# A change to a kernel

A Trainium2 kernel in raw Bass. Each change is traced through the code before it is run; then its result is given, and at the end why.

## The inputs

The reference program's inputs, by name, type and shape:

~~~text
x: float32 [16, 128, 256]
ctx_2048: float32 [16, 128, 256]
g_xattn: float32 [2]
g_ffn: float32 [2]
L0_xattn_time_decay: float32 [256]
L0_xattn_time_first: float32 [256]
L0_ffn_W_q: float32 [256, 128]
L0_ffn_keys: float32 [2, 64, 64]
L0_ffn_down_embed: float32 [512, 256]
L0_ffn_up_embed: float32 [512, 256]
L0_ffn_gate_w: float32 [256, 1024]
L0_ffn_up_w: float32 [256, 1024]
L0_ffn_down_w: float32 [1024, 256]
L1_xattn_Wq: float32 [256, 256]
L1_xattn_Wg: float32 [256, 256]
L1_xattn_bg: float32 [256]
L1_xattn_Wkv: float32 [512, 256]
L1_xattn_Wo: float32 [256, 256]
L1_ffn_expert_bias: float32 [8]
L1_ffn_gate_w: float32 [8, 256]
L1_ffn_w1: float32 [8, 128, 256]
L1_ffn_w2: float32 [8, 256, 128]
L1_ffn_w3: float32 [8, 128, 256]
L1_ffn_sw1: float32 [128, 256]
L1_ffn_sw2: float32 [256, 128]
L1_ffn_sw3: float32 [128, 256]
~~~

## The kernel

This version passes the check below. Parts that the changes do not touch are left out, as marked.

~~~python
from contextlib import ExitStack
import concourse.bass as bass
from concourse import mybir
ALU = mybir.AluOpType
ACT = mybir.ActivationFunctionType
F32 = mybir.dt.float32
F32R = mybir.dt.float32r
BF16 = mybir.dt.bfloat16
U32 = mybir.dt.uint32
AX_X = mybir.AxisListType.X
P = 128
NSEQ = 16
D = 256
C = D // P
GT = 4
GN = GT * P
NG = NSEQ // GT
NK = 64
TOPK = 8
NEXP = 512
EC = NEXP // P
HEADS = 16
HD = D // HEADS
HC = HEADS // C
KVW = P + HC
IC = 1024 // P
NE = 8
LN_EPS = 1e-5
Z_EPS = 1e-6
U_MOST = 60.0
LOWEST = -3.0e38
BANKS = 6
FIRST_MAINS = 3
GROUPS = [range(FIRST_MAINS), range(FIRST_MAINS, NG)]
TILES = NG * GT
def most_blocks(tiles):
    return (2 * P * tiles + NE * (P - 1)) // P
GROUP_BLOCKS = [most_blocks(len(mains) * GT) for mains in GROUPS]
GROUP_PAIRS = [(n + 1) // 2 for n in GROUP_BLOCKS]
PAIRS = sum(GROUP_PAIRS)
SENDS = 8
RESULTS = 6
ROW = D + 1
OUT_ROWS = 2 * P * TILES
LATER = KVW + TOPK * TOPK + C + (2 + C) * NE + TOPK + C * P + 4 * NK + NE * GT + GT + max(GROUP_BLOCKS) + P + 2 * TILES
PAD = P + 1
MAIN_FIRST = [0, 4, 8, 12]
WKV_FIRST = [0, 8, 4, 12]
MLP_UNITS = IC + EC
LAG = 3
RING = LAG + 1
UP = 2 * D
PEER_UP = D
UPS = IC * UP + EC * PEER_UP
def block_cols(w):
    return PEER_UP if w >= IC else UP
def block_at(w):
    return min(w, IC) * UP + max(w - IC, 0) * PEER_UP
def group_of(main):
    return 0 if main < FIRST_MAINS else 1
def pair_of(n):
    return (0, n) if n < GROUP_PAIRS[0] else (1, n - GROUP_PAIRS[0])
def pair_blocks(n):
    grp, i = pair_of(n)
    return min(2, GROUP_BLOCKS[grp] - 2 * i)
def steps(text):
    out = []
    for item in text.split(","):
        kind, g, *which = item.split()
        out += [(kind, int(g), int(part)) for part in which]
    return out
START = """wkv_in 0 0, setup 0 0, wkv_in 0 1, wkv_in 1 0, wkv_in 0 2, split 0 0, wkv_out 0 0, wkv_in 1 1, wkv_out 0 1, wkv_in 1 2,
    wkv_out 0 2 3, split 0 1, kv 0 0, wkv_out 0 4 5, kv 0 1, wkv_out 1 0, wkv_out 0 6 7, x_stats 0 0, wkv_out 1 1, mlp_in 0 0 1,
    wkv_out 1 2, mlp_in 0 2, wkv_out 1 3 4"""
PLAN = {
# ... lines 76 to 136 left out
LAST = """mlp_out 3 0, attn_in 3 0, shared 0 0 1, shared 1 0, shared 2 0, attn_in 3 1, shared 1 1, shared 2 1,
# ... lines 138 to 142 left out
SCHED = steps(START)
# ... lines 144 to 153 left out
APPLY = {"wkv_in": 1, "route_in": 1, "attn_in": 1, "moe_in": 1, "mlp_in": 0}
TRANSPOSE = {kind: part + 1 for kind, part in APPLY.items()}
DEN_SCALE = {(0, 0): 0, (0, 1): 1, (1, 0): 0, (1, 1): 2}
NORM_ACT = {("wkv_in", 1), ("mlp_in", 0)}
XN_ORDER = {s[:2]: n for n, s in enumerate(s for s in SCHED if APPLY.get(s[0]) == s[2])}
SPLIT_ORDER = {s: n for n, s in enumerate(s for s in XN_ORDER if s[0] == "mlp_in")}
STATS = ("wkv_in", "x_stats", "attn_in", "moe_in")
STATS_ORDER = {s[:2]: n for n, s in enumerate(s for s in SCHED if s[0] in STATS and s[2] == 0)}
XN_COUNT = {s: sum(1 for r, m in XN_ORDER.items() if m <= n and (r in NORM_ACT) == (s in NORM_ACT))
            for s, n in XN_ORDER.items()}
ALL_UNITS = [("mlp", f, u) for f in range(NG) for u in range(MLP_UNITS)]
ROUTE_TURN = {s[1]: n for n, s in enumerate(s for s in SCHED if s[0] == "route" and s[2] == 2)}
HID_TURN = {s: n + 1 for n, s in enumerate(s for s in ALL_UNITS if s[2] >= IC)}
def wkv_seqs(g):
    return [WKV_FIRST[g] + t for t in range(GT)]
def route_seqs(g):
    return [2 * g, 2 * g + 1, 2 * g + 8, 2 * g + 9]
def main_seqs(f):
    return [MAIN_FIRST[f] + t for t in range(GT)]
def build(nc, io):
    with ExitStack() as ctx:
        def sb(name, shape, dt=F32):
            return ctx.enter_context(nc.sbuf_tensor(name, shape, dt))
        def sem(name):
            return ctx.enter_context(nc.semaphore(name))
        ring = [ctx.enter_context(nc.psum_tensor(f"ring{k}", [P, GN], F32)) for k in range(BANKS)]
        acc = [ctx.enter_context(nc.psum_tensor(f"acc{k}", [P, 2, D], F32)) for k in range(2)]
# ... lines 181 to 183 left out
        ident = small[:, 0:P]
# ... lines 185 to 189 left out
        at = [0]
        def const(width):
            at[0] += width
            return later[:, at[0] - width:at[0]]
# ... lines 194 to 209 left out
        with nc.sbuf_tensor("ax_l", [P, C, GN], F32R) as ax_l:
# ... lines 211 to 216 left out
        with nc.sbuf_tensor("qg_h", [P, C, UP], F32R) as qg_h:
# ... lines 218 to 220 left out
        exps_t_h = sb("exps_t_h", [P, GN], F32R)
        exps_t_l = sb("exps_t_l", [P, GN], F32R)
        with nc.sbuf_tensor("qg_l", [P, C, UP], F32R) as qg_l:
            pass
        wqg = sb("wqg", [P, C, 2 * D])
        picks = sb("picks", [P, NG, 4, TOPK + NK], BF16)
        exps = sb("exps", [P, NG, 4, TOPK + NK + 1])
        sel_picks = sb("sel_picks", [P, EC, P], BF16)
        sel_exps = sb("sel_exps", [P, EC + 2, P], F32R)
        picks_t = sb("picks_t", [P, GN], BF16)
        mean_rstd = sb("mean_rstd", [P, NSEQ, 2])
        rstd2 = sb("rstd2", [P, NSEQ])
        shift2 = sb("shift2", [P, NSEQ])
# ... lines 234 to 256 left out
        r_sum = sb("r_sum", [P, 4, TOPK])
# ... lines 258 to 264 left out
        with nc.sbuf_tensor("ax_h", [P, C, GN], F32R) as ax_h:
# ... lines 266 to 307 left out
        with nc.sbuf_tensor("up_h", [P, UPS], F32R) as up_h:
# ... lines 309 to 311 left out
        x_rows = [nc.dram_tensor(f"x_rows{grp}", (n * P, ROW), F32, kind="Internal").ap()
                  for grp, n in enumerate(GROUP_BLOCKS)]
        y_rows = nc.dram_tensor("y_rows", (OUT_ROWS, D), F32, kind="Internal").ap()
# ... lines 315 to 362 left out
        y_ready = sem("y_ready")
        k_ready = sem("k_ready")
        diff_ready = sem("diff_ready")
        exp_ready = sem("exp_ready")
        routes_ready = sem("routes_ready")
        exps_high = sem("exps_high")
        hid_ready = sem("hid_ready")
        down_done = sem("down_done")
        acc_free = sem("acc_free")
        gate_ready = sem("gate_ready")
        chosen_ready = sem("chosen_ready")
        shared_ready = sem("shared_ready")
        slots_ready = sem("slots_ready")
# ... lines 376 to 396 left out
        def block_source(w):
            return io["w_mlp"][w] if w < IC else io["w_peer"][w - IC]
        place = {}
        last_xt_read = {}
        def full(eng, key):
            k, n = place[key]
            eng.wait_ge(bank_full[k], n)
            return ring[k]
        def freed(eng, key):
            k, n = place[key]
            eng.wait_ge(bank_free[k], n)
        def weigh_values(eng, g, c):
            ee_a, v = ee_a_of[g], v_of[g]
            eng.wait_ge(ctx_loaded[g], 16 * C)
            freed(eng, (("wkv_in", g), "T", c))
            va = ee_a[c][:, :, :].rearrange("p s (t j) -> p s t j", t=GT)[:, :, :, 1:]
            return eng.tensor_tensor(va[:, 0], va[:, 1], v[c][:, :].rearrange("p (t j) -> p t j", t=GT), ALU.mult)
        def by_token(words):
            return words.rearrange("p (t j) -> p t j", t=GT)[:, :, 1:]
        def past_of(g, c, s):
            return ee_b_of[g][c][:, s, :].rearrange("p (t j) -> p t j", t=GT)[:, :, 0:P]
        def add_past(eng, g, c, s):
            own = by_token(ee_a_of[g][c][:, s, :])
            return eng.scalar_tensor_tensor(own, own, own_weight[:, c:c + 1], past_of(g, c, s), ALU.mult, ALU.add)
        def last_stats(step, seqs):
            if step in STATS_ORDER:
                return STATS_ORDER[step]
            return max(STATS_ORDER[("x_stats", g)] for g in range(NG) if set(seqs) & set(wkv_seqs(g)))
        def step_seqs(step):
            return (main_seqs(step[1]) if step[0] in ("mlp_in", "attn_in", "moe_in") else
                    route_seqs(step[1]) if step[0] == "route_in" else wkv_seqs(step[1]))
        def shifted(step):
            return any(last_stats(s, step_seqs(s)) == STATS_ORDER[step] or
                       s[0] != "wkv_in" and step[0] == "x_stats" and set(step_seqs(s)) & set(wkv_seqs(step[1]))
                       for s in NORM_ACT)
        def free_sem(key):
            return bank_free[place[key][0]]
        def unit_of(f, u):
            return f * MLP_UNITS + u
        def hidden_made(eng, n):
            kind, f, u = ALL_UNITS[n]
            if ALL_UNITS[n] in HID_TURN:
                eng.wait_ge(hid_ready, HID_TURN[ALL_UNITS[n]])
            else:
                freed(eng, ((kind, f), "B", u))
        def sent(eng, grp):
            for k in range(SENDS):
                done = sum(1 for g in range(GROUPS[grp][-1] + 1) for n in range(2 * GT) if (g * 2 * GT + n) % SENDS == k)
                eng.wait_ge(row_sent[k], 16 * done)
        def y_done(eng, n):
            for k in range(RESULTS):
                blocks = sum(pair_blocks(m) for m in range(k, n, RESULTS))
                if blocks:
                    eng.wait_ge(y_sent[k], 16 * blocks)
        def fetch_tile(eng, t):
            y_done(eng, PAIRS)
            if t >= 2:
                eng.wait_ge(y_added, 1)
            rows = slice(((NG - 1) * GT + t) * 2 * P, ((NG - 1) * GT + t + 1) * 2 * P)
            eng.dma_start(tile_homes[t // 2][:, t % 2, :, :],
                          y_rows[rows].rearrange("(a p) d -> p a d", p=P)).then_inc(tile_back[t], 16)
        def by_seq(words):
            return words.rearrange("p (a j h) -> p a h j", a=2, h=2)
        def halves(words):
            return words.rearrange("p (a h j) -> p a h j", a=2, h=2)
        def load_rows(eng, g, b):
            eng.dma_start(x_nat[:, b:b + 2, :], io["x"][b:b + 2].rearrange("b p d -> p b d")).then_inc(x_loaded[g], 16)
        def xt_wait(eng, n):
            if n > 0:
                k, turn = place[last_xt_read[n - 1]]
                eng.wait_ge(bank_full[k], turn)
# ... lines 468 to 472 left out
        def _(pe):
            uses = [0]
            def open_bank(key):
                k, n = uses[0] % BANKS, uses[0] // BANKS + 1
                uses[0] += 1
                place[key] = (k, n)
                if n > 1:
                    pe.wait_ge(bank_free[k], n - 1)
                return ring[k]
            def close_bank(key, last):
                last.then_inc(bank_full[place[key][0]], 1)
            def transpose_xn(step):
                n = XN_ORDER[step]
                pe.wait_ge(xn_scaled if step in NORM_ACT else xn_ready, XN_COUNT[step])
                for c in range(C):
                    key = (step, "T", c)
                    bank = open_bank(key)
                    for t in range(GT):
                        last = pe.transpose(bank[:, t * P:(t + 1) * P], xn[n % 2][:, t, c * P:(c + 1) * P], ident)
                    close_bank(key, last)
            def three_pass(out, wh, wl, xh, xl, first, final):
                pe.matmul(out, wl, xh, start=first, stop=False, skip_group_check=True)
                pe.matmul(out, wh, xl, start=False, stop=False, skip_group_check=True)
                return pe.matmul(out, wh, xh, start=False, stop=final, skip_group_check=True)
            def block_up(step, name, u, place_of):
                key = (step, name, u)
                bank = open_bank(key)
                first = block_at(u)
                for c in range(C):
                    cols = slice(first + place_of(c) * P, first + (place_of(c) + 1) * P)
                    last = three_pass(bank[:, :], up_h[:, cols], up_l[:, cols], xt_h[:, c, :], xt_l[:, c, :],
                                      c == 0, c == C - 1)
                close_bank(key, last)
                return key
            def down(f, u):
                n = unit_of(f, u)
                if u == 0 and f > 0:
                    pe.wait_ge(acc_free, 2 * f)
                hidden_made(pe, n)
                final = u == MLP_UNITS - 1
                for t in range(GT):
                    tok = slice(t * P, (t + 1) * P)
                    last = pe.matmul(acc[t // 2][:, t % 2, :], act_s[n % RING][:, tok], w_down[:, u, :],
                                     start=u == 0 and t % 2 == 0, stop=final, skip_group_check=True)
                last.then_inc(down_done, 1)
            def shared_down(step, g):
                pe.wait_ge(shared_ready, g + 1)
                for p in range(2):
                    key = (step, "S", p)
                    bank = open_bank(key)
                    for t in range(2):
                        tok = slice((2 * p + t) * P, (2 * p + t + 1) * P)
                        last = pe.matmul(bank[:, t * D:(t + 1) * D], hid_shared[g][:, tok], w_shared_down, start=t == 0,
                                         stop=True, skip_group_check=True)
                    close_bank(key, last)
            def transpose_blocks(n):
                pe.wait_ge(blocks_loaded[n % 4], 16 * (n // 4 + 1))
                key = (("blk", n), "T")
                bank = open_bank(key)
                for c in range(C):
                    for j in range(pair_blocks(n)):
                        last = pe.transpose(bank[:, (c * 2 + j) * P:(c * 2 + j + 1) * P],
                                            x_blocks[n % 4][:, j, c * P:(c + 1) * P], ident)
                close_bank(key, last)
            def block_expert(n, j):
                grp, i = pair_of(n)
                return pe.value_load(block_e[0:1, grp, 2 * i + j:2 * i + j + 1], min_val=0, max_val=NE - 1)
            def block_ups(n, experts):
                freed(pe, (("blk", n), "T"))
                key = (("blk", n), "U")
                bank = open_bank(key)
                for j, e in enumerate(experts):
                    for c in range(C):
                        last = pe.matmul(bank[:, j * 2 * P:(j + 1) * 2 * P], x_block_t[n % 2][:, c, j * P:(j + 1) * P],
                                         up_e[:, bass.ds(e * UP + c * 2 * P, 2 * P)], start=c == 0, stop=c == C - 1)
                close_bank(key, last)
            def transpose_hidden(n):
                freed(pe, (("blk", n), "U"))
                key = (("blk", n), "H")
                bank = open_bank(key)
                for j in range(pair_blocks(n)):
                    last = pe.transpose(bank[:, j * P:(j + 1) * P], hid_blocks[n % 2][:, j * P:(j + 1) * P], ident)
                close_bank(key, last)
            def block_downs(n, experts):
                freed(pe, (("blk", n), "H"))
                key = (("blk", n), "D")
                bank = open_bank(key)
                for j, e in enumerate(experts):
                    last = pe.matmul(bank[:, j * D:(j + 1) * D], hid_block_t[n % 2][:, j * P:(j + 1) * P],
                                     w_down[:, bass.ds(e, 1), :].rearrange("p u d -> p (u d)"), start=True, stop=True)
                close_bank(key, last)
            def spread(step, name, k):
                key = (step, name)
                bank = open_bank(key)
                pe.matmul(bank[:, :], sel_exps[:, k, :], exps_t_l[:, :], start=True, stop=False)
                last = pe.matmul(bank[:, :], sel_exps[:, k, :], exps_t_h[:, :], start=False, stop=True)
                close_bank(key, last)
            pe.wait_ge(small_loaded, 16)
            first_use = set()
            experts = {}
            def once(name, sem, n):
                if name not in first_use:
                    first_use.add(name)
                    pe.wait_ge(sem, n)
            for kind, g, part in SCHED:
# ... lines 578 to 632 left out
                elif kind == "peer_in":
                    rg = MAIN_FIRST[g] // GT
                    once("casts", casts_ready, 1)
                    pe.wait_ge(routes_ready, ROUTE_TURN[rg] + 1)
                    key = (("peer_in", g), "PT")
                    bank = open_bank(key)
                    half_words = bank[0:TOPK + NK, 0:GN // 2].bitcast(BF16)
                    for r in range(4):
                        last = pe.transpose(half_words[:, r * P:(r + 1) * P], picks[:, rg, r, :], identb[:, :])
                    close_bank(key, last)
                    key = (("peer_in", g), "ET")
                    bank = open_bank(key)
                    for r in range(4):
                        last = pe.transpose(bank[0:TOPK + NK + 1, r * P:(r + 1) * P], exps[:, rg, r, :], ident)
                    close_bank(key, last)
                elif kind == "mlp" and part > 0:
                    u = part - 1
                    if u == 0:
                        for c in range(C):
                            freed(pe, (("mlp_in", g), "T", c))
                    if u < MLP_UNITS and g == 0:
                        pe.wait_ge(wsplit_l, u + 1)
                    if IC <= u < MLP_UNITS:
                        e = u - IC
                        block_up(step, "A", u, lambda c: c)
                        if e == 0:
                            freed(pe, (("peer_in", g), "PT"))
                            freed(pe, (("peer_in", g), "ET"))
                            spread(step, "EY", EC)
                        key = (step, "RANK", u)
                        bank = open_bank(key)
                        last = pe.matmul(bank[:, :], sel_picks[:, e, :], picks_t[:, :], start=True, stop=True)
                        close_bank(key, last)
                        spread(step, ("EX", u), e)
                        if u == MLP_UNITS - 1:
                            last_xt_read[SPLIT_ORDER[("mlp_in", g)]] = (step, "A", u)
                            spread(step, "OVER", EC + 1)
                    elif u < IC:
                        for w, name in enumerate("AB"):
                            block_up(step, name, u, lambda c: 2 * c + w)
                    if u >= LAG:
                        down(g, u - LAG)
                elif kind == "attn":
# ... lines 676 to 780 left out
        def _(act):
            def split_high(w):
                first, cols = block_at(w), block_cols(w)
                act.wait_ge(stage_loaded[w % 2], 32 * (w // 2 + 1))
                act.activation(up_h[:, first:first + cols], stage[w % 2][:, 0:cols], ACT.Copy).then_inc(wsplit_h, 1)
            def cast_consts():
                act.wait_ge(later_loaded, 16)
                act.wait_ge(sel_loaded, 48)
                act.activation(key_iota[:, :, :].rearrange("p a b -> p (a b)"), key_iota_f, ACT.Copy)
                act.activation(rank_w[:, :], rank_f, ACT.Copy)
                act.activation(bias_g[:, :], bg_cols, ACT.Copy, scale=0.5)
                act.wait_ge(pool_setup, 1)
                act.activation(identb[:, :], ident, ACT.Copy)
                act.activation(sel_picks[:, :, :].rearrange("k c p -> k (c p)"), sel_picks_f, ACT.Copy)
                act.activation(sel_exps[:, :, :].rearrange("k c p -> k (c p)"), sel_exps_f,
                               ACT.Copy).then_inc(casts_ready, 1)
            load_rows(act, 0, wkv_seqs(0)[2])
            act.dma_start(small[:, :], io["small"]).then_inc(small_loaded, 16)
            act.wait_ge(small_loaded, 16)
            act.activation(gates, gates, ACT.Tanh).then_inc(act_setup, 1)
            act.activation(ew[:, :], td, ACT.Exp).then_inc(act_link, 1)
            act.wait_ge(act_link, 1)
            act.activation(ew[:, :], ew[:, :], ACT.Exp, scale=-1.0).then_inc(act_setup, 1)
            act.wait_ge(dve_setup, 1)
            act.activation(own_weight[:, :], own_weight[:, :], ACT.Exp).then_inc(act_setup, 1)
            for kind, g, part in SCHED:
                step = (kind, g)
                ee_a, ee_b = ee_a_of[g], ee_b_of[g]
                if kind == "wkv_out":
                    for c in range(C):
                        if DEN_SCALE.get((g, c)) == part:
                            act.wait_ge(scanned, C * g + c + 1)
                            den = by_token(ee_a[c][:, 1, :])
                            act.activation(den, den, ACT.Copy, scale=own_weight[:, c:c + 1]).then_inc(den_scaled, 1)
                if APPLY.get(kind) == part and step in NORM_ACT:
                    n = XN_ORDER[step]
# ... lines 817 to 829 left out
                elif kind == "wkv_in" and part == 2:
# ... lines 831 to 835 left out
                    for c in range(C):
                        bank = full(act, (step, "T", c))
                        act.activation(by_token(ee_a[c][:, 1, :]), bank[:, :].rearrange("p (t s) -> p t s", t=GT), ACT.Exp,
                                       bias=bias_a[:, c:c + 1]).then_inc(free_sem((step, "T", c)), 1)
                elif kind == "wkv_out" and part in (2, 4):
                    c = part // 2 - 1
                    act.wait_ge(scanned, C * g + c + 1)
                    own = by_token(ee_a[c][:, 0, :])
                    act.activation(own, own, ACT.Copy, scale=own_weight[:, c:c + 1]).then_inc(own_scaled, 1)
                elif kind == "kv" and part < GT:
                    t = part
# ... lines 847 to 853 left out
                    act.activation(v_x[n % 2][:, :, 0:P], bank[:, D:].rearrange("p (c m) -> p c m", c=C),
                                   ACT.Copy).then_inc(free_sem((step, "K", t)), 1)
                elif kind == "split":
                    split_high(part)
                elif kind == "casts" and part == 0:
                    cast_consts()
                elif kind == "route_in" and part == 2:
                    for c in range(C):
                        bank = full(act, (step, "T", c))
                        act.activation(rx_of[g][c], bank[:, :], ACT.Copy).then_inc(free_sem((step, "T", c)), 1)
                elif kind == "route" and part == 0:
                    bank = full(act, (step, "Q"))
                    if g > 1:
                        act.wait_ge(routes_ready, ROUTE_TURN[g - 2] + 1)
                    act.activation(logits_of[g % 2][:, :, :].rearrange("p a b -> p (a b)"), bank[:, :], ACT.Copy).then_inc(free_sem((step, "Q")), 1)
                elif kind == "route" and part == 1:
                    bank = full(act, (step, "R"))
                    act.activation(logits_of[g % 2][:, :, :].rearrange("p a b -> p (a b)"), bank[:, :],
                                   ACT.Copy).then_inc(free_sem((step, "R")), 1)
                elif kind == "route" and part == 4:
                    act.wait_ge(diff_ready, ROUTE_TURN[g] + 1)
                    act.activation(pair_d[:, :, :], pair_d[:, :, :], ACT.Exp)
                    act.activation(exps[:, g, :, 0:TOPK + NK], exps[:, g, :, 0:TOPK + NK], ACT.Exp).then_inc(exp_ready, 1)
                elif kind == "mlp_in" and part == 2:
                    xt_wait(act, SPLIT_ORDER[step])
                    for c in range(C):
                        bank = full(act, (step, "T", c))
                        act.activation(xt_h[:, c, :], bank[:, :], ACT.Copy).then_inc(high_ready, 1)
                elif kind == "qg":
                    act.wait_ge(attn_loaded, 32)
                    full(act, (("kv", NG - 1), "K", GT - 1))
                    act.activation(qg_h[:, part, :], wqg[:, part, :], ACT.Copy).then_inc(qg_high, 1)
                elif kind == "attn_in" and part == 2:
                    for c in range(C):
                        bank = full(act, (step, "T", c))
                        act.activation(ax_h[:, c, :], bank[:, :], ACT.Copy).then_inc(attn_high, 1)
                elif kind == "moe_in" and part == 2:
                    for c in range(C):
                        bank = full(act, (step, "T", c))
                        act.activation(xt_f[:, c, :], bank[:, :], ACT.Copy).then_inc(free_sem((step, "T", c)), 1)
                elif kind == "attn" and part < 2:
                    c = part
# ... lines 896 to 900 left out
                    act.activation(er_s[:, 0, :], bank[:, :], ACT.Exp)
                    act.activation(er_s[:, 1, :], bank[:, :], ACT.Relu).then_inc(free_sem((step, "Q", c)), 1)
                elif kind == "attn" and part < 4:
                    c = part - 2
# ... lines 905 to 908 left out
                    act.activation(gate_t[:, c, :], bank[:, :], ACT.Tanh, bias=bias_g[:, c:c + 1],
                                   scale=0.5).then_inc(free_sem((step, "G", c)), 1)
                elif kind == "moe" and part == 0:
                    bank = full(act, (step, "S"))
                    act.activation(s_e[:, :, :], bank[:, 0:GT * NE].rearrange("p (t e) -> p t e", t=GT), ACT.Exp,
                                   scale=-1.0).then_inc(free_sem((step, "S")), 1)
                elif kind == "peer_in":
                    bank = full(act, (("peer_in", g), "PT"))
                    act.activation(by_seq(picks_t[0:TOPK + NK, :]), halves(bank[0:TOPK + NK, 0:GN // 2].bitcast(BF16)),
                                   ACT.Copy).then_inc(free_sem((("peer_in", g), "PT")), 1)
                    bank = full(act, (("peer_in", g), "ET"))
                    act.activation(by_seq(exps_t_h[0:TOPK + NK + 1, :]), halves(bank[0:TOPK + NK + 1, :]), ACT.Copy).then_inc(exps_high, 1)
                elif kind == "mlp":
                    u = part - 1
                    if u < MLP_UNITS:
                        n = unit_of(g, u)
                        bank = full(act, (step, "A", u))
                        if n >= RING:
                            act.wait_ge(down_done, n - RING + 1)
                        act.activation(act_s[n % RING][:, :], bank[:, :],
                                       ACT.Silu).then_inc(free_sem((step, "A", u)), 1)
                        if u == IC:
                            hidden_made(act, n - 1)
                            bank = full(act, (step, "EY"))
                            act.activation(host_s[:, 0, :], bank[:, :], ACT.Copy).then_inc(free_sem((step, "EY")), 1)
                elif kind == "moe":
                    bank = full(act, (step, "A"))
                    act.activation(hid_shared[g], bank[:, :], ACT.Silu).then_inc(free_sem((step, "A")), 1)
                elif kind == "fetch_tile" and part % 2:
                    fetch_tile(act, part)
# ... lines 939 to 950 left out
                elif kind == "blk":
                    n = part
                    if n == 0:
                        act.wait_ge(down_done, NG * MLP_UNITS)
                    if n < PAIRS:
                        key = (("blk", n), "T")
# ... lines 957 to 960 left out
                        act.activation(x_block_t[n % 2][:, :, 0:wide],
                                       bank[:, :].rearrange("p (c n) -> p c n", c=C)[:, :, 0:wide],
                                       ACT.Copy).then_inc(free_sem(key), 1)
                    if 1 <= n <= PAIRS:
                        bank = full(act, (("blk", n - 1), "U"))
# ... lines 966 to 971 left out
                    if 2 <= n <= PAIRS + 1:
# ... lines 973 to 976 left out
                        wide = pair_blocks(n - 2) * P
                        act.activation(hid_block_t[n % 2][:, 0:wide], bank[:, 0:wide], ACT.Copy).then_inc(free_sem(key), 1)
                    if n >= 3:
                        key = (("blk", n - 3), "D")
# ... lines 981 to 985 left out
                        act.activation(y_blocks[(n - 3) % RESULTS][:, 0:wide], bank[:, 0:wide], ACT.Copy,
                                       scale=gates[:, 3:4]).then_inc(free_sem(key), 1)
        @block.vector
        def _(dve):
            links = [0]
            def link(ins):
                links[0] += 1
                ins.then_inc(dve_link, 1)
                dve.wait_ge(dve_link, links[0])
            def free(key, ins):
                ins.then_inc(free_sem(key), 1)
                freed(dve, key)
            def moments(step, seqs):
                n = STATS_ORDER[step] % 2
                kept = mean_rstd[:, seqs[0]:seqs[0] + GT, :] if step[0] == "x_stats" else mv[:, n, :, :]
                for t, b in enumerate(seqs):
                    last = dve.bn_stats(stats[:, n, t, :], x_nat[:, b, :])
                link(last)
                for t in range(GT):
                    last = dve.bn_aggr(kept[:, t, :], stats[:, n, t, :])
                link(last)
                if shifted(step):
                    dve.tensor_scalar(minus_mean[:, n, :], kept[:, :, 0], -1.0, None, ALU.mult)
                dve.tensor_scalar(var_eps[:, n, :], kept[:, :, 1], LN_EPS, None, ALU.add).then_inc(var_ready, 1)
# ... lines 1010 to 1023 left out
            def residual(out, bank, gate):
                return dve.scalar_tensor_tensor(out, bank, gates[:, gate:gate + 1], out, ALU.mult, ALU.add)
            for kind, g, part in SCHED:
# ... lines 1027 to 1105 left out
                    link(last)
                elif kind == "route" and part == 4:
                    for r in range(4):
                        dve.match_replace(pair_rep[:, r, :], pair_top[:, r, :], pairs[:, r, :], LOWEST)
                    dve.tensor_tensor(pair_d[:, :, :], pairs[:, :, :],
                                      pair_top[:, :, 0:1].broadcast_to([P, 4, TOPK * TOPK]), ALU.subtract)
                    dve.tensor_tensor(exps[:, g, :, 0:TOPK], logits[:, 0:4, 0:TOPK],
                                      top_v[:, 0:4, 0:1].broadcast_to([P, 4, TOPK]), ALU.subtract)
                    dve.tensor_tensor(exps[:, g, :, TOPK:TOPK + NK], logits[:, 4:8, :],
                                      top_v[:, 4:8, 0:1].broadcast_to([P, 4, NK]), ALU.subtract).then_inc(diff_ready, 1)
                    dve.wait_ge(diff_ready, ROUTE_TURN[g] + 1)
                elif kind == "route" and part == 5:
                    dve.tensor_copy(ix_f[:, :, :], top_i[:, 0:4, :])
                    dve.tensor_copy(iy_b[:, :, :], top_i[:, 4:8, :])
                    link(dve.tensor_tensor(pair_rep[:, :, :], pairs[:, :, :], pair_rep[:, :, :], ALU.not_equal))
# ... lines 1121 to 1142 left out
                elif kind == "route" and part == 8:
                    dve.wait_ge(exp_ready, ROUTE_TURN[g] + 1)
                    link(dve.tensor_tensor(pair_d[:, :, :], pair_d[:, :, :], pair_rep[:, :, :], ALU.mult))
                    pd = pair_d[:, :, :].rearrange("p r (i j) -> p r i j", i=TOPK)
                    link(dve.tensor_reduce(r_sum[:, :, :], pd, AX_X, ALU.add))
                    link(dve.tensor_reduce(r_z[:, :], r_sum[:, :, :], AX_X, ALU.add))
                    link(dve.reciprocal(r_z[:, :], r_z[:, :]))
                    zb = r_z[:, :].unsqueeze(2).broadcast_to([P, 4, TOPK])
                    dve.tensor_tensor(exps[:, g, :, 0:TOPK], exps[:, g, :, 0:TOPK], zb, ALU.mult)
                    link(dve.tensor_tensor(r_sum[:, :, :], r_sum[:, :, :], zb, ALU.mult))
                    link(dve.scalar_tensor_tensor(r_sum[:, :, :], ix_f[:, :, :], float(NEXP // NK), r_sum[:, :, :],
                                                  ALU.is_ge, ALU.mult))
                    dve.tensor_reduce(exps[:, g, :, TOPK + NK], r_sum[:, :, :], AX_X, ALU.add).then_inc(routes_ready, 1)
                    dve.wait_ge(routes_ready, ROUTE_TURN[g] + 1)
                elif kind == "attn_in" and part == 2:
                    for c in range(C):
                        dve.wait_ge(attn_high, C * g + c + 1)
                        bank = full(dve, (step, "T", c))
                        dve.tensor_tensor(ax_l[:, c, :], bank[:, :], ax_h[:, c, :].bitcast(F32),
                                          ALU.subtract).then_inc(free_sem((step, "T", c)), 1)
                elif kind == "mlp_in" and part == 2:
                    n = SPLIT_ORDER[step]
                    for c in range(C):
                        dve.wait_ge(high_ready, C * n + c + 1)
                        bank = full(dve, (step, "T", c))
                        dve.tensor_tensor(xt_l[:, c, :], bank[:, :], xt_h[:, c, :].bitcast(F32),
                                          ALU.subtract).then_inc(free_sem((step, "T", c)), 1)
                elif kind == "peer_in":
                    dve.wait_ge(exps_high, g + 1)
                    bank = full(dve, (("peer_in", g), "ET"))
                    dve.tensor_tensor(by_seq(exps_t_l[0:TOPK + NK + 1, :]), halves(bank[0:TOPK + NK + 1, :]),
                                      by_seq(exps_t_h[0:TOPK + NK + 1, :].bitcast(F32)),
                                      ALU.subtract).then_inc(free_sem((("peer_in", g), "ET")), 1)
                elif kind == "mlp" and 1 <= part <= MLP_UNITS:
                    u = part - 1
                    n = unit_of(g, u)
                    s = act_s[n % RING]
                    if u >= IC:
                        if u == IC:
# ... lines 1182 to 1189 left out
                        free((step, ("EX", u)), dve.tensor_tensor(w, w, bank[:, :], ALU.mult))
                        if u == MLP_UNITS - 1:
                            bank = full(dve, (step, "OVER"))
                            free((step, "OVER"), dve.tensor_tensor(w, w, bank[:, :], ALU.add))
# ... lines 1194 to 1268 left out
                elif kind == "moe":
                    a = hid_shared[g]
                    freed(dve, (step, "A"))
                    bank = full(dve, (step, "B"))
                    dve.tensor_tensor(a, bank[:, :], a, ALU.mult).then_inc(free_sem((step, "B")), 1)
                    freed(dve, (step, "B"))
                    dve.sem_inc(shared_ready, 1)
                elif kind == "place" and part == 1:
# ... lines 1277 to 1314 left out
                    link(dve.tensor_reduce(at, places, AX_X, ALU.add))
                    dve.tensor_copy(slots[:, own, :], at).then_inc(slots_ready, 1)
                    dve.wait_ge(slots_ready, g + 1)
                elif kind == "place" and part == 2:
# ... lines 1319 to 1337 left out
                elif kind == "blk":
# ... lines 1339 to 1343 left out
                    if 0 <= n < PAIRS:
# ... lines 1345 to 1348 left out
                        dve.wait_ge(block_silu, n + 1)
                        dve.tensor_tensor(a, both[:, :, 1, :], a, ALU.mult).then_inc(free_sem((("blk", n), "U")), 1)
                elif kind == "gather":
                    q = part
# ... lines 1353 to 1364 left out
        def _(pool):
            def split_low(w):
                first, cols = block_at(w), block_cols(w)
                low = up_l[:, first:first + cols]
                pool.wait_ge(wsplit_h, w + 1)
                pool.tensor_tensor(low, stage[w % 2][:, 0:cols], up_h[:, first:first + cols].bitcast(F32),
                                   ALU.subtract).then_inc(wsplit_l, 1)
            pool.memset(minus_half[:, :], -0.5)
            pool.memset(ones[:, :], 1.0)
# ... lines 1374 to 1384 left out
            for kind, g, part in SCHED:
# ... lines 1386 to 1422 left out
                elif kind == "qg":
                    pool.wait_ge(qg_high, part + 1)
                    pool.tensor_tensor(qg_l[:, part, :], wqg[:, part, :], qg_h[:, part, :].bitcast(F32),
                                       ALU.subtract).then_inc(qg_low, 1)
                elif kind == "clear":
                    pool.wait_ge(k_ready, NSEQ)
# ... lines 1429 to 1440 left out
                elif kind == "blk" and part >= 3:
# ... lines 1442 to 1445 left out
                    for j in range(pair_blocks(n)):
                        pool.indirect_dma_start(
                            y_rows, bass.IndirectOffsetOnAxis(ap=block_home[:, n, j:j + 1], axis=0),
                            y_blocks[n % RESULTS][:, j * D:(j + 1) * D], None, bounds_check=OUT_ROWS - 1,
                            oob_is_err=False).then_inc(y_sent[n % RESULTS], 16)
        @block.sync
        def _(sp):
            def load_x(g):
                for p in range(2):
                    b = wkv_seqs(g)[2 * p]
                    load_rows(sp, g, b)
            def load_block(w):
                if w >= MLP_UNITS:
                    return
                if w >= 2:
                    sp.wait_ge(wsplit_l, w - 1)
                cols = block_cols(w)
                sp.dma_start(stage[w % 2][:, 0:cols], block_source(w)[:, 0:cols]).then_inc(stage_loaded[w % 2], 16)
                sp.dma_start(w_down[:, w, :], block_source(w)[:, cols:]).then_inc(stage_loaded[w % 2], 16)
            def load_ctx(g):
                for c in range(C):
                    sp.dma_start(v_of[g][c][:, :], io["ctx_t"][g, :, c, :]).then_inc(ctx_loaded[g], 16)
            def load_pair(n):
                if n >= PAIRS:
                    return
                grp, i = pair_of(n)
                sent(sp, grp)
                if n >= 4:
                    full(sp, (("blk", n - 4), "T"))
                    sp.wait_ge(home_ready, n - 3)
                wide = pair_blocks(n)
                sp.dma_start(x_blocks[n % 4][:, 0:wide, :],
                             x_rows[grp][i * 2 * P:(i * 2 + wide) * P].rearrange("(j p) d -> p j d", p=P)).then_inc(
                    blocks_loaded[n % 4], 16)
# ... lines 1480 to 1492 left out
            for kind, g, part in SCHED:
# ... lines 1494 to 1515 left out
                elif kind == "expert":
                    e = part
                    sp.wait_ge(down_done, unit_of(NG - 1, e) + 1)
                    sp.dma_start(up_e[:, e * UP:(e + 1) * UP], io["w_moe"][1 + e][:, 0:UP]).then_inc(experts_loaded, 16)
                    sp.dma_start(w_down[:, e, :], io["w_moe"][1 + e][:, UP:]).then_inc(experts_loaded, 16)
# ... lines 1521 to 1544 left out
def kernel(**inputs):
# ... lines 1546 to 1549 left out
    def chunked(w):
        return np.ascontiguousarray(w.reshape(-1, P, w.shape[-1]).transpose(1, 0, 2))
    def blocks(ups, down):
        up = np.stack(ups).reshape(len(ups), C, P, -1, P).transpose(3, 2, 1, 0, 4)
        return np.concatenate([up.reshape(-1, P, C * len(ups) * P), down.reshape(-1, P, D)], 2)
    def everywhere(v):
        return np.ascontiguousarray(np.broadcast_to(v, (P,) + v.shape))
# ... lines 1557 to 1566 left out
    mask = np.concatenate([head[:, None] == head[None, :], head[:, None] == np.arange(HC)[None, :]], 1)
    f32 = np.float32
    sel_picks = np.zeros((P, EC, P), f32)
    sel_exps = np.zeros((P, EC + 2, P), f32)
    for p in range(P):
        for c in range(EC):
            sel_picks[c * P // NK + p // NK, c, p] = sel_exps[c * P // NK + p // NK, c, p] = 1
            sel_picks[TOPK + p % NK, c, p] = 1
        sel_exps[TOPK + p % NK, EC, p] = 1
    sel_exps[TOPK + NK, EC + 1, P - 1] = 1
    arrays = {
        "x": a["x"],
        "ctx_t": ctx_g,
        "small": np.concatenate([
            np.eye(P, dtype=f32), a["L0_xattn_time_decay"].reshape(C, P).T, a["L0_xattn_time_first"].reshape(C, P).T,
            everywhere(np.stack([a["g_xattn"], a["g_ffn"]], 1).reshape(-1))], 1),
        "later": np.concatenate([
# ... lines 1584 to 1586 left out
            everywhere(np.tile(np.minimum(np.arange(GT, dtype=f32), 1), NE)),
# ... lines 1588 to 1603 left out
    for name, v in arrays.items():
        v = np.ascontiguousarray(v)
        feeds[f"in_{name}"] = v
        io[name] = nc.dram_tensor(f"in_{name}", v.shape, mybir.dt.from_np(v.dtype), kind="ExternalInput").ap()
    io["out"] = nc.dram_tensor("out_x", (NSEQ, P, D), F32, kind="ExternalOutput").ap()
# ... lines 1609 to 1612 left out
~~~

## The check

Each version is built for the chip and then run in the instruction-level simulator with its race detector on. The run must end, and the outputs must be finite and agree with the reference within bounds. A version can fail by a data race, a semaphore race, a deadlock, NaN or inf, wrong values, a read of memory that it has not written, or a refusal by the build. The simulator fills memory that was never written with NaN and refuses most reads of bytes that still belong to an earlier tile.

## Change 1, to the kernel above

~~~diff
--- before.py
+++ after.py
@@ -17,6 +17,10 @@
 NG = NSEQ // GT
 NK = 64
 TOPK = 8
+X_AT = NK
+OVER_AT = NK + TOPK
+HIGH_AT = OVER_AT + 1
+EXPS = HIGH_AT + TOPK + 1
 NEXP = 512
 EC = NEXP // P
 HEADS = 16
@@ -224,7 +228,7 @@
             pass
         wqg = sb("wqg", [P, C, 2 * D])
         picks = sb("picks", [P, NG, 4, TOPK + NK], BF16)
-        exps = sb("exps", [P, NG, 4, TOPK + NK + 1])
+        exps = sb("exps", [P, NG, 4, EXPS])
         sel_picks = sb("sel_picks", [P, EC, P], BF16)
         sel_exps = sb("sel_exps", [P, EC + 2, P], F32R)
         picks_t = sb("picks_t", [P, GN], BF16)
@@ -366,6 +370,7 @@
         exp_ready = sem("exp_ready")
         routes_ready = sem("routes_ready")
         exps_high = sem("exps_high")
+        exps_stacked = sem("exps_stacked")
         hid_ready = sem("hid_ready")
         down_done = sem("down_done")
         acc_free = sem("acc_free")
@@ -561,11 +566,12 @@
                     last = pe.matmul(bank[:, j * D:(j + 1) * D], hid_block_t[n % 2][:, j * P:(j + 1) * P],
                                      w_down[:, bass.ds(e, 1), :].rearrange("p u d -> p (u d)"), start=True, stop=True)
                 close_bank(key, last)
-            def spread(step, name, k):
+            def spread(step, name, k, stacked):
                 key = (step, name)
                 bank = open_bank(key)
-                pe.matmul(bank[:, :], sel_exps[:, k, :], exps_t_l[:, :], start=True, stop=False)
-                last = pe.matmul(bank[:, :], sel_exps[:, k, :], exps_t_h[:, :], start=False, stop=True)
+                if not stacked:
+                    pe.matmul(bank[:, :], sel_exps[:, k, :], exps_t_l[:, :], start=True, stop=False)
+                last = pe.matmul(bank[:, :], sel_exps[:, k, :], exps_t_h[:, :], start=stacked, stop=True)
                 close_bank(key, last)
             pe.wait_ge(small_loaded, 16)
             first_use = set()
@@ -643,7 +649,7 @@
                     key = (("peer_in", g), "ET")
                     bank = open_bank(key)
                     for r in range(4):
-                        last = pe.transpose(bank[0:TOPK + NK + 1, r * P:(r + 1) * P], exps[:, rg, r, :], ident)
+                        last = pe.transpose(bank[0:EXPS, r * P:(r + 1) * P], exps[:, rg, r, :], ident)
                     close_bank(key, last)
                 elif kind == "mlp" and part > 0:
                     u = part - 1
@@ -658,15 +664,17 @@
                         if e == 0:
                             freed(pe, (("peer_in", g), "PT"))
                             freed(pe, (("peer_in", g), "ET"))
-                            spread(step, "EY", EC)
+                            spread(step, "EY", EC, False)
                         key = (step, "RANK", u)
                         bank = open_bank(key)
                         last = pe.matmul(bank[:, :], sel_picks[:, e, :], picks_t[:, :], start=True, stop=True)
                         close_bank(key, last)
-                        spread(step, ("EX", u), e)
+                        if e == 0:
+                            pe.wait_ge(exps_stacked, g + 1)
+                        spread(step, ("EX", u), e, True)
                         if u == MLP_UNITS - 1:
                             last_xt_read[SPLIT_ORDER[("mlp_in", g)]] = (step, "A", u)
-                            spread(step, "OVER", EC + 1)
+                            spread(step, "OVER", EC + 1, True)
                     elif u < IC:
                         for w, name in enumerate("AB"):
                             block_up(step, name, u, lambda c: 2 * c + w)
@@ -873,7 +881,7 @@
                 elif kind == "route" and part == 4:
                     act.wait_ge(diff_ready, ROUTE_TURN[g] + 1)
                     act.activation(pair_d[:, :, :], pair_d[:, :, :], ACT.Exp)
-                    act.activation(exps[:, g, :, 0:TOPK + NK], exps[:, g, :, 0:TOPK + NK], ACT.Exp).then_inc(exp_ready, 1)
+                    act.activation(exps[:, g, :, 0:OVER_AT], exps[:, g, :, 0:OVER_AT], ACT.Exp).then_inc(exp_ready, 1)
                 elif kind == "mlp_in" and part == 2:
                     xt_wait(act, SPLIT_ORDER[step])
                     for c in range(C):
@@ -917,7 +925,7 @@
                     act.activation(by_seq(picks_t[0:TOPK + NK, :]), halves(bank[0:TOPK + NK, 0:GN // 2].bitcast(BF16)),
                                    ACT.Copy).then_inc(free_sem((("peer_in", g), "PT")), 1)
                     bank = full(act, (("peer_in", g), "ET"))
-                    act.activation(by_seq(exps_t_h[0:TOPK + NK + 1, :]), halves(bank[0:TOPK + NK + 1, :]), ACT.Copy).then_inc(exps_high, 1)
+                    act.activation(by_seq(exps_t_h[0:EXPS, :]), halves(bank[0:EXPS, :]), ACT.Copy).then_inc(exps_high, 1)
                 elif kind == "mlp":
                     u = part - 1
                     if u < MLP_UNITS:
@@ -1109,9 +1117,9 @@
                         dve.match_replace(pair_rep[:, r, :], pair_top[:, r, :], pairs[:, r, :], LOWEST)
                     dve.tensor_tensor(pair_d[:, :, :], pairs[:, :, :],
                                       pair_top[:, :, 0:1].broadcast_to([P, 4, TOPK * TOPK]), ALU.subtract)
-                    dve.tensor_tensor(exps[:, g, :, 0:TOPK], logits[:, 0:4, 0:TOPK],
+                    dve.tensor_tensor(exps[:, g, :, X_AT:OVER_AT], logits[:, 0:4, 0:TOPK],
                                       top_v[:, 0:4, 0:1].broadcast_to([P, 4, TOPK]), ALU.subtract)
-                    dve.tensor_tensor(exps[:, g, :, TOPK:TOPK + NK], logits[:, 4:8, :],
+                    dve.tensor_tensor(exps[:, g, :, 0:NK], logits[:, 4:8, :],
                                       top_v[:, 4:8, 0:1].broadcast_to([P, 4, NK]), ALU.subtract).then_inc(diff_ready, 1)
                     dve.wait_ge(diff_ready, ROUTE_TURN[g] + 1)
                 elif kind == "route" and part == 5:
@@ -1148,11 +1156,15 @@
                     link(dve.tensor_reduce(r_z[:, :], r_sum[:, :, :], AX_X, ALU.add))
                     link(dve.reciprocal(r_z[:, :], r_z[:, :]))
                     zb = r_z[:, :].unsqueeze(2).broadcast_to([P, 4, TOPK])
-                    dve.tensor_tensor(exps[:, g, :, 0:TOPK], exps[:, g, :, 0:TOPK], zb, ALU.mult)
+                    scores = exps[:, g, :, X_AT:OVER_AT]
+                    dve.tensor_tensor(exps[:, g, :, HIGH_AT:HIGH_AT + TOPK], scores, zb, ALU.mult)
+                    dve.tensor_tensor(scores, scores, zb, ALU.mult)
                     link(dve.tensor_tensor(r_sum[:, :, :], r_sum[:, :, :], zb, ALU.mult))
                     link(dve.scalar_tensor_tensor(r_sum[:, :, :], ix_f[:, :, :], float(NEXP // NK), r_sum[:, :, :],
                                                   ALU.is_ge, ALU.mult))
-                    dve.tensor_reduce(exps[:, g, :, TOPK + NK], r_sum[:, :, :], AX_X, ALU.add).then_inc(routes_ready, 1)
+                    for at in (OVER_AT, HIGH_AT + TOPK):
+                        last = dve.tensor_reduce(exps[:, g, :, at], r_sum[:, :, :], AX_X, ALU.add)
+                    last.then_inc(routes_ready, 1)
                     dve.wait_ge(routes_ready, ROUTE_TURN[g] + 1)
                 elif kind == "attn_in" and part == 2:
                     for c in range(C):
@@ -1170,9 +1182,10 @@
                 elif kind == "peer_in":
                     dve.wait_ge(exps_high, g + 1)
                     bank = full(dve, (("peer_in", g), "ET"))
-                    dve.tensor_tensor(by_seq(exps_t_l[0:TOPK + NK + 1, :]), halves(bank[0:TOPK + NK + 1, :]),
-                                      by_seq(exps_t_h[0:TOPK + NK + 1, :].bitcast(F32)),
-                                      ALU.subtract).then_inc(free_sem((("peer_in", g), "ET")), 1)
+                    free((("peer_in", g), "ET"), dve.tensor_tensor(
+                        by_seq(exps_t_l[0:EXPS, :]), halves(bank[0:EXPS, :]), by_seq(exps_t_h[0:EXPS, :].bitcast(F32)),
+                        ALU.subtract))
+                    dve.tensor_copy(exps_t_h[X_AT:HIGH_AT, :], exps_t_l[X_AT:HIGH_AT, :].bitcast(F32)).then_inc(exps_stacked, 1)
                 elif kind == "mlp" and 1 <= part <= MLP_UNITS:
                     u = part - 1
                     n = unit_of(g, u)
@@ -1570,10 +1583,12 @@
     sel_exps = np.zeros((P, EC + 2, P), f32)
     for p in range(P):
         for c in range(EC):
-            sel_picks[c * P // NK + p // NK, c, p] = sel_exps[c * P // NK + p // NK, c, p] = 1
-            sel_picks[TOPK + p % NK, c, p] = 1
-        sel_exps[TOPK + p % NK, EC, p] = 1
-    sel_exps[TOPK + NK, EC + 1, P - 1] = 1
+            sel_picks[c * P // NK + p // NK, c, p] = sel_picks[TOPK + p % NK, c, p] = 1
+            for at in (X_AT, HIGH_AT):
+                sel_exps[at + c * P // NK + p // NK, c, p] = 1
+        sel_exps[p % NK, EC, p] = 1
+    for at in (OVER_AT, HIGH_AT + TOPK):
+        sel_exps[at, EC + 1, P - 1] = 1
     arrays = {
         "x": a["x"],
         "ctx_t": ctx_g,
~~~

### Trace

1. The hunks, in order.
 - Constants: X_AT=64, OVER_AT=72, HIGH_AT=73, EXPS=82.
 - `exps` grows from 73 to 82 words in its last dimension.
 - A new semaphore `exps_stacked`.
 - `spread` gets a `stacked` flag, which drops the `exps_t_l` matmul.
 - The ET transpose writes 82 PSUM partitions.
 - EY is called unstacked. EX and OVER are called stacked, behind a new wait placed after EY and RANK.
 - ACT's Exp covers columns 0:72, and its ET copy covers 82 rows.
 - Route part 4 swaps the x and y columns.
 - Route part 8 writes x scores and OVER twice.
 - DVE's `peer_in` subtracts over 82 rows, then copies rows 64:73 of `exps_t_l` into `exps_t_h`.
 - `sel_exps` follows the new layout.

2. Size and operands. `exps` grows by 4*4*9*4 = 576 bytes per partition; the total cannot be formed from the printed parts. The ET transpose takes [128,82] to `bank[0:82, r*128:(r+1)*128]`, four times 128 fp32 words, which is exactly one 2 KiB bank. The new copy starts at partition 64 on both sides, has one SBUF input, and keeps 4-byte elements. Its output is F32R, like other DVE outputs here. These operands show no conflict with PSUM or element alignment.

3. Is every column of `exps` written before the transpose? Route part 4 writes 0:64 and 64:72, both before the increment of `diff_ready`. ACT exponentiates 0:72 after that and raises `exp_ready`. Route part 8 waits for it, writes 73:81 from `scores`, then scales 64:72 in place. The loop over `at` writes 72 and 81. `routes_ready` rides on the write of 81, the last DVE instruction, and VectorE's queue is strict FIFO, by the Trainium skill's PSUM page. All 82 columns have a writer, and PE waits `routes_ready`.

4. Does scaling `scores` in place spoil the HIGH copy? The first multiply reads `scores` and writes 73:81; the second then reads and writes 64:72. This is a read followed by a later write on one in-order engine, and the second does not read the first's output. `r_sum` is linked before both reductions. This likely closes; the links close `r_sum`.

5. Arithmetic, by hand. For c=0, p=0, `sel_exps` picks rows 64 and 73; for c=3, p=127, offset 6+1=7 picks rows 71 and 80. After the copy, rows 64:73 of `exps_t_h` hold the low parts and rows 73:82 the high parts. One matmul with `start=True, stop=True` gives low+high. OVER picks 72 and 81, also low+high. EY picks rows p%64, where `exps_t_h` still holds high parts, and adds `exps_t_l`. `picks` keeps its old layout, and so does `sel_picks`. The values agree with the old two-pass sums.

6. Unused rows 82:128 enter the matmul with weight zero. The initialiser of those rows is not printed. The passing matmuls already read rows 73:128, which no printed line wrote, so a clear lies in the left-out lines; its extent is not visible, but it must reach rows 82 and above for the old sums to be finite.

7. Same-engine dependence of the copy. `free(...)` attaches the bank increment to the subtract and then runs `freed(dve, key)`, so DVE waits for the subtract to complete before the copy reads `exps_t_l`. The skill's VectorE page warns that a same-engine read after write is otherwise stale; this wait closes it. ACT's earlier write of `exps_t_h` is covered by `dve.wait_ge(exps_high, g + 1)`.

8. Does the new copy meet a PE read? The copy writes `exps_t_h[64:73, :]`. At u==IC, e==0, PE executes `freed(pe, (("peer_in", g), "ET"))` and then `spread(step, "EY", EC, False)`, whose second matmul reads `exps_t_h[:, :]`, all 128 partitions. Zero weights do not remove that read. The ET bank is freed by the subtract, before the copy. `pe.wait_ge(exps_stacked, g + 1)` comes only after EY and RANK. For g=0, the ET increment releases both PE's EY and DVE's copy. In the other direction, DVE waits for nothing from EY before copying. So no printed wait orders these two accesses directly.

9. Could an indirect chain order them? If `peer_in` precedes early `mlp` parts of the same g, later DVE frees of "B" banks follow the copy, and PE's bank reuse may wait on them. With six banks and no other steps between, take `peer_in` just before part 6 (u=5): the uses are PT, ET, A5, B5, A6, B6, A7, B7, A8, EY, and EY reuses B5's bank, freed by DVE after the copy. That orders it. With `peer_in` just before part 7 (u=6): PT, ET, A6, B6, A7, B7, A8, EY, so EY reuses A6's bank, which ACT frees. `down` at u=7 waits only on B of u=4. That does not order it. Just before part 8, EY reuses PT's bank, freed by ACT, with the same result. The placement of `peer_in` is in the left-out PLAN lines, as are interleaved steps that may shift the banks. The chain is therefore possible but not shown.

10. EX and OVER. They follow `exps_stacked >= g+1`; the copy increments it once per `peer_in`, reaching 1 to 4. PE's wait covers every copied row, and ACT's rows are covered through the subtract. No DVE wait depends on these matmuls before the copy, so no cycle arises.

11. Next group's overwrite. ACT rewrites `exps_t_h` only after ET is full. With `peer_in` of the next group issued behind the previous group's OVER, PE's in-order matmul completion covers the earlier reads. DVE's copy comes later still. This adds no hazard beyond step 8.

12. Weighing. Layout, sums, initialisation of written columns, and the EX and OVER ordering hold. The one open place is EY's full-height read of `exps_t_h` beside DVE's copy into rows 64:73, because the new wait stands one read too late. It would be met as a race at the first u==IC, with finite and correct values. An unseen schedule position could order it through bank reuse, so the forecast is a data race with moderate confidence.

Verdict before the run: it fails with a data race (chance of passing: 40 in 100).

### Result

The version failed with a data race.

~~~text
RaceCondition: Single-core race (core 0)
READ(exps_t_h) without proper synchronization with prior op WRITE(exps_t_h) which is DVE instruction #162, but this READ is only synchronized with DVE instructions through #161.
Prior Instruction I-4778 : DVE TensorCopy wait:S[bank_free5]>=7 out=[dt.float32r@exps_t_h_set+32768:[[512, 9], [1, 512]]] in=[dt.float32@exps_t_l_set+32768:[[512, 9], [1, 512]]]  update:S[exps_stacked]++1
Current Instruction I-340 :  PE Matmult out=[dt.float32@ring1_set:[[512, 128], [1, 512]]] in=[dt.float32r@exps_t_h_set:[[512, 128], [1, 512]], dt.float32r@sel_exps_set+512:[[768, 128], [1, 128]]] start_tensor_calc=False stop_tensor_calc=True tile_size=(128, 128) tile_position=(0, 0)  update:S[bank_full1]++1
~~~

## Trying a fix

Step 8 found this fault. The message's WRITE is the DVE TensorCopy into `exps_t_h` that raises `exps_stacked`; its READ is the full-height PE Matmult closing EY, `start_tensor_calc=False`. DVE #161 but not #162 is covered. The wait on `exps_stacked` must precede EY.

~~~diff
--- before.py
+++ after.py
@@ -665,4 +665,5 @@
                             freed(pe, (("peer_in", g), "PT"))
                             freed(pe, (("peer_in", g), "ET"))
+                            pe.wait_ge(exps_stacked, g + 1)
                             spread(step, "EY", EC, False)
                         key = (step, "RANK", u)
@@ -670,6 +671,4 @@
                         last = pe.matmul(bank[:, :], sel_picks[:, e, :], picks_t[:, :], start=True, stop=True)
                         close_bank(key, last)
-                        if e == 0:
-                            pe.wait_ge(exps_stacked, g + 1)
                         spread(step, ("EX", u), e, True)
                         if u == MLP_UNITS - 1:
~~~

All reads of `exps_t_h` by EY, EX and OVER now follow the DVE copy. EY keeps its sum: it weighs rows 0:64, while the copy changes only 64:73. DVE needs nothing from EY before the copy, so the earlier wait closes no cycle. The count stays one per group. The residual risk is a fault hidden behind the first, in the unseen clear of the unused rows or in the outputs; it weighs little. Chance of passing: 90 in 100.

The patched version passed the check.

The run confirms that awaiting `exps_stacked` before EY orders the pair and that no second fault shows in the check; the patched version was not run on a chip. It cures the fault and keeps all of the change. It gives up the chance for EY's low matmul, which reads `exps_t_l` and not `exps_t_h`, and for RANK at e == 0 to run beside the copy. The printed code shows no second place with this fault.

## Why change 1 failed

The rule comes from the message: an increment covers its engine's work only up to the instruction that carries it. The subtract frees the ET bank and the copy comes after it, so a wait on that bank says nothing of the copy. In the original kernel no DVE copy followed the subtract, so the ET wait covered all of DVE's `peer_in` work.

On a chip, by the code, EY weighs only rows `p % NK`, 0 to 63, so rows 64 to 72 carry zero weight: old or new finite words give the same sum. PE and DVE have separate SBUF ports, says the Trainium skill's SBUF page. Only the checker objects (not run on a chip).

The trace in hindsight. The forecast was right, and step 8 decided it. Step 9 has two false lines. "EY reuses A6's bank": PT, ET, A6, B6, A7, B7, A8, EY puts EY six uses after ET, so it reuses ET's bank, freed by the subtract. "Just before part 8, EY reuses PT's bank": EY comes five uses after PT, so it reuses the bank opened just before PT. Neither changes the finding. The failing run settles the doubt about an accidental chain: nothing ordered the pair. Step 9 rested on left-out PLAN lines, step 6 on a left-out clear. The patched version passed with the sums as step 5 worked them out.

To carry over. When a write is added after the instruction whose increment frees a consumer, check every read that touches the bytes it writes, zero-weighted rows included. A read meant to see the new data must be ordered after the write, for example by a wait on the write's own increment or, for a compute write, on that of a later compute instruction of its engine; any other such read must be ordered before or after it.
